# A change to a kernel

A Trainium2 kernel in raw Bass. Each change is traced through the code before it is run; then its result is given, and at the end why.

## The inputs

From the reference program:

~~~python
kernel_name = 'mk_prb_d4_jaxref_r8_e63c30'
~~~

The reference program's inputs, by name, type and shape:

~~~text
L0_attn_x: float32 [4, 1024, 128]
L0_attn_W: float32 [128, 128]
L0_attn_bias: float32 [128]
L0_ffn_W_r: float32 [128, 128]
L0_ffn_W_k: float32 [128, 128]
L0_ffn_W_v: float32 [128, 128]
L0_ffn_mu_r: float32 [128]
L0_ffn_mu_k: float32 [128]
L1_attn_qkv: float32 [128, 3, 16, 64]
L1_attn_out_w: float32 [16, 64, 128]
L1_attn_rpe_bias: float32 [16, 256]
L1_ffn_gate_w: float32 [128, 8]
L1_ffn_gate_b: float32 [8]
L1_ffn_w1: float32 [8, 128, 512]
L1_ffn_b1: float32 [8, 512]
L1_ffn_w2: float32 [8, 512, 128]
L1_ffn_b2: float32 [8, 128]
L1_ffn_ln_g: float32 [128]
L1_ffn_ln_b: float32 [128]
L2_attn_Wq: float32 [128, 128]
L2_attn_Wk: float32 [128, 128]
L2_attn_Wv: float32 [128, 128]
L2_attn_Wo: float32 [128, 128]
L2_ffn_router_w: float32 [128, 8]
L2_ffn_router_b: float32 [8]
L2_ffn_w1: float32 [8, 128, 512]
L2_ffn_b1: float32 [8, 512]
L2_ffn_w2: float32 [8, 512, 128]
L2_ffn_b2: float32 [8, 128]
L2_ffn_ow1: float32 [128, 512]
L2_ffn_ob1: float32 [512]
L2_ffn_ow2: float32 [512, 128]
L2_ffn_ob2: float32 [128]
L3_attn_conv_w: float32 [128, 1, 3]
L3_attn_maa_x: float32 [128]
L3_attn_maa_w: float32 [128]
L3_attn_maa_k: float32 [128]
L3_attn_maa_v: float32 [128]
L3_attn_maa_r: float32 [128]
L3_attn_maa_g: float32 [128]
L3_attn_maa_w1: float32 [128, 160]
L3_attn_maa_w2: float32 [5, 32, 128]
L3_attn_time_decay: float32 [128]
L3_attn_decay_w1: float32 [128, 64]
L3_attn_decay_w2: float32 [64, 128]
L3_attn_Wr: float32 [128, 128]
L3_attn_Wk: float32 [128, 128]
L3_attn_Wv: float32 [128, 128]
L3_attn_Wg: float32 [128, 128]
L3_attn_Wo: float32 [128, 128]
L3_attn_ln_w: float32 [128]
L3_attn_ln_b: float32 [128]
L3_attn_gate_w: float32 [128, 128]
L3_attn_gate_b: float32 [128]
L3_ffn_W_r: float32 [128, 128]
L3_ffn_W_k: float32 [128, 128]
L3_ffn_W_v: float32 [128, 128]
L3_ffn_mu_r: float32 [128]
L3_ffn_mu_k: float32 [128]
~~~

## The kernel

This version passes the check below. Parts that the changes do not touch are left out, as marked.

~~~python
import concourse.bass as bass
from concourse import mybir
from contextlib import ExitStack
import numpy as np
F32 = mybir.dt.float32
BF16 = mybir.dt.bfloat16
U32 = mybir.dt.uint32
I32 = mybir.dt.int32
ALU = mybir.AluOpType
ACT = mybir.ActivationFunctionType
AX = mybir.AxisListType
P = 128
B, T = 4, 1024
N = B * T
NT = N // P
TT = T // P
CH = 512
CT = CH // P
# ... lines 19 to 23 left out
    def sb(self, name, shape, dt=F32):
        return self.ctx.enter_context(self.nc.sbuf_tensor(f"{self.tag}_{name}", shape, dt))
    def ps(self, name, shape=(P, CH), dt=F32):
        return self.ctx.enter_context(self.nc.psum_tensor(f"{self.tag}_{name}", list(shape), dt))
    def sem(self, name):
        s = self.nc.alloc_semaphore(f"{self.tag}_{name}")
        self.sems.append(s)
        return s
# ... lines 32 to 35 left out
def load_columns(sp, sem, dst, src, lo=0, hi=None):
    hi = hi or src.shape[1]
# ... lines 38 to 42 left out
    ph = Phase(nc, "init")
# ... lines 44 to 66 left out
def layernorm(nc, G, tag, loads=None):
    ph = Phase(nc, tag)
    X, XNT = G["X"], G["XNT"]
    stats = ph.sb("stats", [P, NT, 6])
    mean = ph.sb("mean", [P, NT])
    half = ph.sb("half", [P, NT])
# ... lines 73 to 77 left out
    XR = G["XR"]
# ... lines 79 to 130 left out
def channel_mix(nc, G, tag, wr, wk, wv, mu_r, mu_k, attn=None):
    ph = Phase(nc, tag)
    X, XNT = G["X"], G["XNT"]
# ... lines 134 to 148 left out
        ph.sem(n) for n in names)
    with nc.Block() as block:
        @block.vector
        def _(dve):
# ... lines 153 to 157 left out
            with dve.Fori(0, B) as b:
# ... lines 159 to 177 left out
                for h in range(2):
                    c = b * 2 + h
                    dve.wait_ge(tr_done, c + 1)
                    xv = X[:, bass.ds(b * TT + h * CT, CT), :]
# ... lines 182 to 194 left out
        def _(pe):
# ... lines 196 to 199 left out
            pe.sem_inc(x_done, 2)
            with pe.Fori(0, B) as b:
# ... lines 202 to 210 left out
                for h in range(2):
                    c = b * 2 + h
                    pe.wait_ge(k2_done, c + 1)
                    pe.matmul(psr[h][:, :], wv, k2[:, h, :], start=True, stop=True).then_inc(v_done, 1)
# ... lines 215 to 221 left out
def tables(nc, G, rpe, slopes, tab1, qstack, ktail):
    ph = Phase(nc, "tab")
    K = P - 1
# ... lines 225 to 232 left out
    made, scanned, filled, cut, stored = (ph.sem(n) for n in ("made", "scanned", "filled", "cut", "stored"))
    with nc.Block() as block:
        @block.gpsimd
        def _(pool):
# ... lines 237 to 241 left out
            pool.memset(t1[:, 0:K], -30000.0).then_inc(made, 1)
        @block.vector
        def _(dve):
            dve.wait_ge(made, 1)
            dve.tensor_tensor_scan(t1[:, K:K + S], rpe, zero[:, 0:S], 0.0, ALU.add, ALU.add).then_inc(scanned, 1)
            dve.tensor_scalar(t2[:, :], dist[:, :], slopes, None, ALU.mult).then_inc(cut, 1)
            dve.wait_ge(scanned, 1)
            dve.tensor_scalar(t1[:, K + S:K + T], zero[:, S:T], t1[:, K + S - 1:K + S], None,
                              ALU.add).then_inc(filled, 1)
            dve.wait_ge(cut, 1)
            dve.tensor_copy(tail[:, 3, :], t2[:, :]).then_inc(cut, 1)
            dve.wait_ge(cut, 2)
            dve.tensor_tensor(rest[:, :], t2[:, :], tail[:, 3, :], ALU.subtract).then_inc(cut, 1)
            dve.wait_ge(cut, 3)
            dve.tensor_copy(tail[:, 4, :], rest[:, :]).then_inc(cut, 1)
            dve.wait_ge(cut, 4)
            dve.tensor_tensor(tail[:, 5, :], rest[:, :], tail[:, 4, :], ALU.subtract).then_inc(filled, 1)
        @block.sync
        def _(sp):
            sp.wait_ge(filled, 2)
            sp.dma_start(tab1, t1[:, :]).then_inc(stored, 16)
            for b in range(B):
                sp.dma_start(qstack[b * H:(b + 1) * H, 72:78, :], qtail[:, :, :]).then_inc(stored, 16)
                sp.dma_start(ktail[b * H:(b + 1) * H, :, :], tail[:, :, :]).then_inc(stored, 16)
            sp.wait_ge(stored, 16 * (1 + 2 * B))
# ... lines 267 to 295 stand in the diff
    rsum, rinv = ph.sb("rsum", [P, U]), ph.sb("rinv", [P, U])
    pS = [ph.ps(f"S{i}") for i in range(NB)]
# ... lines 298 to 458 stand in the diff
                for t in range(CT):
# ... lines 460 to 526 stand in the diff
        def _(act):
            def project_v(p, s, half):
# ... lines 529 to 656 stand in the diff
    ph.end()
def alibi_split(nc, G, wq, wk, wv, V9, qstack, kparts, scale):
    ph = Phase(nc, "a2s")
    XNT = G["XNT"]
    QF, KF, RQ, RK, vT = (ph.sb(n, [P, T]) for n in ("QF", "KF", "RQ", "RK", "vT"))
    parts = ph.sb("parts", [P, 2, 3, T], BF16)
    pQ, pK, pV, pW = (ph.ps(n, (P, T)) for n in ("Q", "K", "V", "W"))
    q_ps, k_ps, v_ps, f_sb, k_sb, v_sb, w_ps, w_sb = (
        ph.sem(n) for n in ("qps", "kps", "vps", "fsb", "ksb", "vsb", "wps", "wsb"))
    high, rest, stored, ones_set, passed = (ph.sem(n) for n in ("high", "rest", "stored", "onesset", "passed"))
    HU = V9.shape[2]
    STORES = 16 * 12
    QR, KR = qstack.shape[1], kparts.shape[1]
    with nc.Block() as block:
        @block.tensor
        def _(pe):
            with pe.Fori(0, B) as b:
                for ps, w, done in ((pQ, wq, q_ps), (pK, wk, k_ps), (pV, wv, v_ps)):
                    if ps is pQ:
                        pe.wait_ge(rest, b * 6 + 6)
                    for half in range(2):
                        ins = pe.matmul(ps[:, half * CH:(half + 1) * CH], w,
                                        XNT[:, b, 1 + half * CH:1 + (half + 1) * CH], start=True, stop=True)
                    ins.then_inc(done, 1)
                pe.wait_ge(v_sb, b + 1)
                pe.wait_ge(w_sb, b + 1)
                for j in range(TT):
# ... lines 684 to 686 left out
        def _(act):
            with act.Fori(0, B) as b:
                act.wait_ge(q_ps, b + 1)
                act.activation(QF[:, :], pQ[:, :], ACT.Copy, scale=scale).then_inc(f_sb, 1)
                act.wait_ge(k_ps, b + 1)
                act.copy(KF[:, :], pK[:, :]).then_inc(f_sb, 1)
                act.wait_ge(stored, (b + 1) * STORES)
                act.wait_ge(f_sb, b * 2 + 1)
                act.copy(parts[:, 0, 0, :], QF[:, :]).then_inc(high, 1)
                act.wait_ge(f_sb, b * 2 + 2)
                act.copy(parts[:, 1, 0, :], KF[:, :]).then_inc(high, 1)
                act.wait_ge(v_ps, b + 1)
                act.copy(vT[:, :], pV[:, :]).then_inc(v_sb, 1)
        @block.vector
        def _(dve):
            dve.sem_inc(rest, 6)
            dve.sem_inc(w_sb, 1)
            with dve.Fori(0, B) as b:
                for s, F, R in ((0, QF, RQ), (1, KF, RK)):
                    dve.wait_ge(high, b * 2 + s + 1)
                    dve.tensor_tensor(R[:, :], F[:, :], parts[:, s, 0, :], ALU.subtract).then_inc(rest, 1)
                    dve.wait_ge(rest, b * 6 + s * 3 + 7)
                    dve.tensor_copy(parts[:, s, 1, :], R[:, :]).then_inc(rest, 1)
                    dve.wait_ge(rest, b * 6 + s * 3 + 8)
                    dve.tensor_tensor(parts[:, s, 2, :], R[:, :], parts[:, s, 1, :], ALU.subtract).then_inc(rest, 1)
                dve.wait_ge(w_ps, b + 1)
                for h in range(2):
                    for g in range(4):
                        src = pW[:, h * CH:(h + 1) * CH].rearrange("p (t g u d) -> p g u t d", t=CT, g=4, u=HU)
# ... lines 716 to 723 left out
        def _(sp):
            sp.sem_inc(stored, STORES)
            with sp.Fori(0, B) as b:
                for a in range(3):
                    if a == 0:
                        sp.wait_ge(high, b * 2 + 1)
                    else:
                        sp.wait_ge(rest, b * 6 + 7 + a)
                    for c in range(3):
                        dst = bass.AP(qstack.tensor, (b * 16 * QR + a * 24 + c * 8) * T, [[QR * T, 16], [T, 8], [1, T]])
                        sp.dma_start(dst, parts[:, 0, a, :]).then_inc(stored, 16)
# ... lines 735 to 743 left out
def alibi_attention(nc, G, V9, qstack, kparts, ktail):
    ph = Phase(nc, "a2")
    HU = V9.shape[2]
    IT = V9.shape[1]
    MR = 72
    mix = G["XR"][:, :, :].rearrange("p a b -> p (a b)").rearrange("p (i t c) -> p i t c", i=IT, t=TT)
    QS = [ph.sb(f"QS{u}", [P, T], BF16) for u in range(HU)]
    KS = [ph.sb(f"KS{u}", [P, T], BF16) for u in range(HU)]
    identb, maskq, maskk = (ph.sb(n, [P, P], BF16) for n in ("identb", "maskq", "maskk"))
    Vg = ph.sb("Vg", [P, HU, TT, 32])
    NP = 4
    PT = ph.sb("PT", [P, NP, CH])
# ... lines 756 to 759 left out
    rinv = ph.sb("rinv", [P, 2, CT, HU])
    pS = [ph.ps(f"S{i}") for i in range(2)]
    pE = [ph.ps(f"E{i}") for i in range(2)]
    pO = [ph.ps(f"O{i}") for i in range(2)]
# ... lines 764 to 766 left out
    U = len(sunits)
    HELD = 3
    zeroed, consts = ph.sem("zeroed"), ph.sem("consts")
# ... lines 770 to 772 left out
    s_ps, s_max, m_all, m_ps, m_sb, m_part, m_row = (
        ph.sem(n) for n in ("sps", "smax", "mall", "mps", "msb", "mpart", "mrow"))
    e_ps, e_sb, weighed, v_sb = (ph.sem(n) for n in ("eps", "esb", "weighed", "vsb"))
    passed, passed_pe = ph.sem("passed"), ph.sem("passedpe")
    o_sb, t_ps, r_inv, t_used = (ph.sem(n) for n in ("osb", "tps", "rinvs", "tused"))
    def loops(eng, body):
        with eng.Fori(0, IT - 1) as it:
            body(it, False)
        body(IT - 1, True)
    with nc.Block() as block:
        @block.gpsimd
        def _(pool):
# ... lines 785 to 788 left out
            pool.tensor_copy(identb[:, :], G["ident"][:, :]).then_inc(consts, 1)
# ... lines 790 to 796 left out
            def values(it, u):
                pool.tensor_copy(Vg[:, u, :, 0:9], V9[:, bass.ds(it, 1), u, :, :]
                                 .rearrange("p o t d -> p (o t) d")).then_inc(v_sb, 1)
            def split(h, s):
                pool.wait_ge(m_sb, h + 1)
                pool.sem_inc(passed, 1)
                pool.tensor_copy(mrow[:, s, 0, :], minus[:, :]).then_inc(m_part, 1)
                pool.wait_ge(m_part, h * 3 + 1)
                pool.tensor_tensor(res[:, :], minus[:, :], mrow[:, s, 0, :], ALU.subtract).then_inc(m_part, 1)
                pool.wait_ge(m_part, h * 3 + 2)
                pool.sem_inc(passed, 1)
                pool.tensor_copy(mrow[:, s, 1, :], res[:, :]).then_inc(m_part, 1)
                pool.wait_ge(m_part, h * 3 + 3)
                pool.tensor_tensor(mrow[:, s, 2, :], res[:, :], mrow[:, s, 1, :], ALU.subtract).then_inc(m_row, 1)
# ... lines 811 to 823 left out
        def _(sp):
            def load(it, u):
                h = it * HU + u
                sp.dma_start(QS[u][0:MR + 6, :], bass.AP(qstack.tensor, h * (MR + 6) * T, [[T, MR + 6], [1, T]]))\
                  .then_inc(stack_in[u], 16)
                sp.dma_start(KS[u][0:MR, :], bass.AP(kparts.tensor, h * 24 * T, [[0, 3], [T, 24], [1, T]]))\
                  .then_inc(stack_in[u], 16)
                sp.dma_start(KS[u][MR:MR + 6, :], bass.AP(ktail.tensor, h * 6 * T, [[T, 6], [1, T]]))\
                  .then_inc(stack_in[u], 16)
# ... lines 833 to 937 left out
            def body(it, last):
                for u in range(HU):
                    for n, (c, j) in enumerate(eunits):
                        at = (it * HU + u) * U + n
                        off = max(0, j * P - c * CH)
                        act.wait_ge(e_ps, at + 1)
                        act.wait_ge(weighed, at + 1)
                        act.activation(PT[:, n % NP, off:CH], pE[n % 2][:, off:CH], ACT.Exp).then_inc(e_sb, 1)
                        if n == (1 if u == 0 else 0) and not (last and u == HU - 1):
                            rows(it * HU + u + 1)
# ... lines 948 to 965 left out
            def normalise(it, c):
                v = pX[1 - c][:, :].rearrange("p (t u d) -> p t u d", t=CT, u=HU)
                dve.wait_ge(t_ps, 2 * it + c + 1)
                dve.reciprocal(rinv[:, c, :, :], v[:, :, :, 8]).then_inc(r_inv, 1)
                dve.wait_ge(r_inv, 2 * it + c + 1)
                out = (mix[:, it, c * CT:(c + 1) * CT, :] if isinstance(it, int) else
                       mix[:, bass.ds(it, 1), c * CT:(c + 1) * CT, :].rearrange("p o t c -> p (o t) c"))
                dve.tensor_tensor(out.rearrange("p t (u d) -> p t u d", u=HU), v[:, :, :, 0:8],
                                  rinv[:, c, :, :].unsqueeze(3).to_broadcast([P, CT, HU, 8]), ALU.mult).then_inc(t_used, 1)
            def body(it, last):
                for u in range(HU):
                    h = it * HU + u
                    ahead = not (last and u + 2 >= HU)
                    for k in range(U):
                        if ahead:
                            maximum(h + 2, u % 2, k)
                        if u == HU - 1 and k == 6:
                            empty(it, 0, CT)
                        if u == HU - 1 and k == U - HELD:
                            empty(it, 1, U)
                    if ahead:
                        join(h + 2, u % 2)
                for c in range(2):
                    normalise(it, c)
# ... lines 990 to 996 left out
    ph = Phase(nc, "a2o")
    X = G["X"]
    mix = G["XR"][:, :, :].rearrange("p a b -> p (a b)").rearrange("p (i t c) -> p i t c", i=4 * B, t=TT)
    rows = ph.sb("rows", [P, 2, CT, 4, 32])
    mT = ph.sb("mT", [P, 2, CH])
    pT = [ph.ps(f"T{i}") for i in range(2)]
    pY = [ph.ps(f"Y{i}") for i in range(2)]
    r_sb, t_ps, t_sb, y_ps, y_sb = (ph.sem(n) for n in ("rsb", "tps", "tsb", "yps", "ysb"))
    chunks = NT // CT
# ... lines 1006 to 1008 left out
            def turn(c):
                if c >= 2:
                    pe.wait_ge(t_sb, c - 1)
                pe.wait_ge(r_sb, c + 1)
                for j in range(CT):
                    ins = pe.transpose(pT[c % 2][:, j * P:(j + 1) * P],
                                       rows[:, c % 2, j, :, :].rearrange("p g d -> p (g d)"), G["ident"][:, :])
                ins.then_inc(t_ps, 1)
# ... lines 1017 to 1051 left out
    ph = Phase(nc, tag)
    X, XNT = G["X"], G["XNT"]
# ... lines 1054 to 1067 left out
    on = ph.sb("on", [P, CT, P])
    pU = [ph.ps(f"U{i}") for i in range(3)]
    pY = [ph.ps(f"Y{i}") for i in range(2)]
    pR = ph.ps("R")
# ... lines 1072 to 1218 left out
    ph = Phase(nc, tag)
    X, XNT, XR = G["X"], G["XNT"], G["XR"]
# ... lines 1221 to 1229 left out
        ph.sb(n, [P, NT]) for n in ("eid", "rank", "valid", "inval", "spare", "slot", "scf", "gaf", "tmp"))
# ... lines 1231 to 1243 left out
    const, zeroed, scattered, loaded, stored, ob_in = (
        ph.sem(n) for n in ("const", "zeroed", "scattered", "loaded", "stored", "obin"))
# ... lines 1246 to 1248 left out
        ph.sem(n) for n in ("slots", "btps", "btsb", "up", "actup", "down", "actdown", "ytps", "ytsb", "valid"))
# ... lines 1250 to 1432 left out
def wkv(nc, G, tag, w):
    ph = Phase(nc, tag)
    X, XNT = G["X"], G["XNT"]
    HK = 8
    GN_EPS = 1e-5 * 64
    dx, x5, t5a, xa, xb = (ph.sb(n, [P, T]) for n in ("dx", "x5", "t5a", "xa", "xb"))
# ... lines 1439 to 1442 left out
    Sb = ph.sb("Sb", [P, 2, T + 1])
# ... lines 1444 to 1451 left out
    def loops(eng, body):
        with eng.Fori(0, B - 1) as b:
            body(b, False)
        body(B - 1, True)
# ... lines 1456 to 1459 left out
    with nc.Block() as block:
# ... lines 1461 to 1561 left out
        def _(act):
# ... lines 1563 to 1569 left out
            def body(b, last):
# ... lines 1571 to 1594 left out
        def _(dve):
# ... lines 1596 to 1610 left out
            def body(b, last):
# ... lines 1612 to 1657 left out
                step("g2", dve.tensor_scalar(xb[:, :], xa[:, :], w["ln_w"], w["ln_b"], ALU.mult, ALU.add))
                step("gn", dve.tensor_tensor(xa[:, :], xb[:, :], g[:, :], ALU.mult))
                dve.wait_ge(S("o_ps"), b + 1)
                xv = X[:, bass.ds(b * TT, TT), :]
# ... lines 1662 to 1665 left out
    ph = Phase(nc, "fin")
# ... lines 1667 to 1673 left out
def pack(inputs):
    a = {k: np.asarray(v) for k, v in inputs.items()}
    cols, at = [[], [], []], {}
# ... lines 1677 to 1680 left out
        at[name] = (part, sum(c.shape[1] for c in cols[part]), m.shape[1])
# ... lines 1682 to 1715 left out
    w2 = a["L3_attn_maa_w2"]
# ... lines 1717 to 1725 left out
    rows = np.stack([a["L1_ffn_ln_g"], a["L1_ffn_ln_b"], a["L2_ffn_ob2"]])
    return [np.ascontiguousarray(np.concatenate(c, 1)) for c in cols] + [np.ascontiguousarray(rows)], at
def build(nc, x, wts, rows, out, at, stages="0f1g23h"):
    with ExitStack() as ctx:
        def sb(name, shape, dt=F32):
            return ctx.enter_context(nc.sbuf_tensor(name, shape, dt))
        G = dict(X=sb("X", [P, NT, P]), XNT=sb("XNT", [P, B, TP]), XR=sb("XR", [P, NT, P]),
                 WA=sb("WA", [P, max(wts[0].shape[1], wts[2].shape[1])]), ident=sb("ident", [P, P]),
# ... lines 1734 to 1736 left out
        G["WB"] = inner.enter_context(nc.sbuf_tensor("WB", [P, wts[1].shape[1]], F32))
        def w(name, rows=P):
            part, lo, n = at[name]
            return (G["WA"], G["WB"], G["WA"])[part][0:rows, lo:lo + n]
        constants(nc, G, wts, at["rpe"][1])
        if "0" in stages:
            layernorm(nc, G, "n0")
            channel_mix(nc, G, "l0", w("L0W_r"), w("L0W_k"), w("L0W_v"), w("L0mu_r"), w("L0mu_k"), (w("W0"), w("b0")))
        layernorm(nc, G, "n1", lambda sp: sp.wait_ge(G["in1"], G["in1_n"]))
        tab1 = nc.dram_tensor("tab1", [16, P - 1 + T], F32).ap()
        qstack = nc.dram_tensor("qstack", [B * 16, 78, T], BF16).ap()
        ktail = nc.dram_tensor("ktail", [B * 16, 6, T], BF16).ap()
        tables(nc, G, w("rpe", 16), w("slopes", 16), tab1, qstack, ktail)
# ... lines 1750 to 1756 stand in the diff
            ybuf = nc.dram_tensor("slot_out", [8 * 160 + 1, P], F32).ap()
            moe_capacity(nc, G, "f2", w("rw"), w("rb", 8), w("x1"), w("xb1"), w("x2"), w("xb2"), w("ow1"), w("ob1"),
                         w("ow2"), rows, buf, ybuf)
        if "2" in stages:
            kparts = nc.dram_tensor("kparts", [B * 16, 24, T], BF16).ap()
            with nc.sbuf_tensor("V9", [P, 4 * B, 4, TT, 9], F32) as V9:
                alibi_split(nc, G, w("L2q"), w("L2k"), w("L2v"), V9, qstack, kparts, 8 ** -0.5)
                alibi_attention(nc, G, V9, qstack, kparts, ktail)
                alibi_out(nc, G, w("L2o"))
        inner.close()
        in3 = nc.alloc_semaphore("in3")
        layernorm(nc, G, "n3", lambda sp: sp.wait_ge(in3, load_columns(sp, in3, G["WA"], wts[2])))
        if "3" in stages:
            names = ("conv_w maa_x maa_w maa_k maa_v maa_r maa_g time_decay ln_w ln_b gate_b maa_w1 maa_w2 decay_w1 decay_w2 "
                     "Wr Wk Wg Wo gate_w Wv8 mean8 pick").split()
# ... lines 1772 to 1777 left out
def kernel(**inputs):
# ... lines 1779 to 1781 left out
    packed, at = pack(inputs)
# ... lines 1783 to 1789 left out
~~~

## The check

Each version is built for the chip and then run in the instruction-level simulator with its race detector on. The run must end, and the outputs must be finite and agree with the reference within bounds. A version can fail by a data race, a semaphore race, a deadlock, NaN or inf, wrong values, a read of memory that it has not written, or a refusal by the build. The simulator fills memory that was never written with NaN and refuses most reads of bytes that still belong to an earlier tile. The race detector takes semaphore waits and drains, with what follows from them, as order. Queue order serves between TensorE's matmuls and transposes, except in the row-tile case below; on another engine it does not order a compute instruction's write after an earlier compute instruction's read, whatever the distance. It also counts as data races, when nothing orders them, two engines on one PSUM bank and 32-partition quadrant, reads included; two matmuls from different row tiles of one tiling mode into one bank and quadrant; and two Pool instructions in which different Q7 cores both read or both write the same 16 partitions, the cores being counted from each operand's start partition. A wait on an engine's compute instruction covers its earlier compute instructions. Most reads of SBUF or PSUM bytes last written under another tensor's name are refused, padding included.

## Change 1, to the kernel above

~~~diff
--- before.py
+++ after.py
@@ -267,29 +267,27 @@
     ph.end()
 def attention(nc, G, wq_all, wk_all, wv_all, wo_all, tab, scale, w1, w2):
     ph = Phase(nc, "a1")
-    X, XNT = G["X"], G["XNT"]
+    X, XNT, XR = G["X"], G["XNT"], G["XR"]
     HG = 2
     D = P // HG
-    NG = wq_all.shape[1] // P
+    NG = 8
     IT = NG * B
     U = HG * TT
     K = P - 1
-    units = [(u, i) for u in range(HG) for i in range(TT)]
-    chunks = [(n, c) for n, (u, i) in enumerate(units) for c in range(i // CT + 1)]
+    chunks = [(i, c, u) for i in range(TT) for c in range(i // CT + 1) for u in range(HG)]
+    turns = [(i, u, c) for i in range(TT) for u in range(HG) for c in range(i // CT + 1)]
     R = len(chunks)
-    last = {n: k for k, (n, c) in enumerate(chunks)}
-    joined = [n for n, (u, i) in enumerate(units) if i >= CT]
+    chunk_at = {key: k for k, key in enumerate(chunks)}
+    turn_at = {key: k for k, key in enumerate(turns)}
+    JOIN = HG * (TT - CT)
+    HALF = R // 2
     NB = 3
     wq, wk, wv, wo = ph.sb("wq", [P, P]), ph.sb("wk", [P, P]), ph.sb("wv", [P, P]), ph.sb("wo", [P, P])
-    tb = ph.sb("tb", [P, HG, T])
-    xb = ph.sb("xb", [P, T])
-    Qf, Kf = ph.sb("Qf", [P, T]), ph.sb("Kf", [P, T])
-    parts = [ph.sb(f"parts{n}", [P, 3, T], BF16) for n in "qk"]
-    QS = [ph.sb(f"QS{s}", [P, HG, 2, T], BF16) for s in range(2)]
-    KS = ph.sb("KS", [P, HG, 3, T], BF16)
-    NPB = 4
-    Pb = G["XR"][:, :, :].rearrange("p (s k) d -> p s (k d)", s=NPB)
-    Sb, PT = w1.rearrange("p (n s t) -> p n s t", n=2, s=2)[:, 0], w1.rearrange("p (n s t) -> p n s t", n=2, s=2)[:, 1]
+    tb = ph.sb("tb", [P, 2, HG, T])
+    Qf, Kf = ph.sb("Qf", [P, 2, T]), ph.sb("Kf", [P, 2, T])
+    PT = ph.sb("PT", [P, 4, T])
+    S_low = w1.rearrange("p (n t) -> p n t", n=4)
+    S_high = XR[:, :, :].rearrange("p (n k) d -> p n (k d)", n=4)
     V = [w2[:, s * T:(s + 1) * T].rearrange("p (j d) -> p j d", j=TT) for s in range(2)]
     mU = [w2[:, (2 + s) * T:(3 + s) * T] for s in range(2)]
     nmax, half_max = ph.sb("nmax", [P, U]), ph.sb("halfmax", [P, 2, U])
@@ -298,161 +296,105 @@
     pT = [ph.ps(f"T{i}") for i in range(2)]
     pO = [ph.ps(f"O{i}") for i in range(2)]
     pP = ph.ps("P")
-    zeroed, w_ok, x_ok, wo_ok, cut, passed = (ph.sem(n) for n in ("zeroed", "wok", "xok", "wook", "cut", "passed"))
-    stack_a, stack_b = ph.sem("stacka"), ph.sem("stackb")
-    LA, LB, LQ = 16 * 14, 16 * 6, 16 * 8
-    tb_in, tb_ok = [ph.sem(f"tbin{u}") for u in range(HG)], [ph.sem(f"tbok{u}") for u in range(HG)]
+    zeroed, w_ok, wv_ok, wo_ok = (ph.sem(n) for n in ("zeroed", "wok", "wvok", "wook"))
+    tb_in = [ph.sem(f"tbin{s}") for s in range(2)]
     q_ps, k_ps, v_ps, q_sb, k_sb, v_sb = (ph.sem(n) for n in ("qps", "kps", "vps", "qsb", "ksb", "vsb"))
-    s_ps, s_sb, m_ok, p_sb, t_ps, t_sb_a, t_sb_d = (
-        ph.sem(n) for n in ("sps", "ssb", "mok", "psb", "tps", "tsba", "tsbd"))
-    pv_ps, o_sb, y_ps, x_sb, r_inv, n_sb = (ph.sem(n) for n in ("pvps", "osb", "yps", "xsb", "rinvs", "nsb"))
-    passed_dve, passed_pe, high = ph.sem("passeddve"), ph.sem("passedpe"), ph.sem("high")
-    on_act = [n % 3 != 1 for n, c in chunks]
-    acts = [k for k in range(R) if on_act[k]]
-    dves = [k for k in range(R) if not on_act[k]]
-    OUT = {6: 0, 7: 1}
-    EARLY = {14: 4}
-    LATE = {0: 0, 1: 1, 2: 2, 3: 3, 15: 5}
-    HIGHS = {3: 0, 5: 1}
-    TAKE = EARLY | {n + 1: j for n, j in LATE.items()}
-    def copied(k):
-        return (t_sb_a, len(acts), acts.index(k) + 1) if on_act[k] else (t_sb_d, len(dves), dves.index(k) + 1)
+    s_ps, s_sb, m_ok, p_sb, r_inv, n_sb = (ph.sem(n) for n in ("sps", "ssb", "mok", "psb", "rinvs", "nsb"))
+    passed_dve, passed_pool = ph.sem("passeddve"), ph.sem("passedpool")
+    t_ps, t_sb_a, t_sb_d, pv_ps, o_sb, y_ps, x_sb = (
+        ph.sem(n) for n in ("tps", "tsba", "tsbd", "pvps", "osb", "yps", "xsb"))
+    PROJECT = {0: 0, 1: 1, 2: 2, 3: 3, 6: 4}
+    OUT = {4: 0, 5: 1}
     def length(i):
         return (i + 1) * P
-    def span(n, c):
-        return c * CH, min((c + 1) * CH, length(units[n][1]))
-    def place(it, n):
-        return it + n // U, n % U
+    def span(i, c):
+        return c * CH, min((c + 1) * CH, length(i))
+    def soft(i, u):
+        return (S_low, S_high)[i % 4 // 2][:, i % 2 * HG + u, 0:length(i)]
+    def ahead(it, b, i):
+        return it + i // TT, (b + i // TT) % B, i % TT
     def loops(eng, body):
-        with eng.Fori(0, NG) as g:
-            with eng.Fori(0, B // 2) as h:
-                body(g * B + h * 2, 0, 3 - h * 2, h * 2 + 1)
-                body(g * B + h * 2 + 1, 1, h * 2, 2 - h * 2)
+        with eng.Fori(0, NG // 2) as g2:
+            for gp in range(2):
+                for b in range(B):
+                    body(g2, gp, b)
+    def number(g2, gp, b):
+        return g2 * (2 * B) + (gp * B + b)
     with nc.Block() as block:
         @block.sync
         def _(sp):
-            def load(g, u):
-                src = bass.AP(tab.tensor, (g * HG + u) * (K + T), [[1, P], [1, T]])
-                sp.dma_start(tb[:, u, :], src).then_inc(tb_in[u], 16)
-            def stack(p, s, bias):
-                sp.wait_ge(cut, p * 6 + 9)
+            def load(g, s):
                 for u in range(HG):
-                    rows = slice(u * D, (u + 1) * D)
-                    for n, (lo, hi) in enumerate(((0, 1), (0, 2))):
-                        sp.dma_start(QS[s][0:D, u, n, :], parts[0][rows, lo, :]).then_inc(stack_a, 16)
-                        sp.dma_start(QS[s][D:P, u, n, :], parts[0][rows, hi, :]).then_inc(stack_a, 16)
-                sp.wait_ge(cut, p * 6 + 12)
-                for u, done in ((0, stack_a), (1, stack_b)):
-                    sp.wait_ge(s_ps, p * R + R // HG * (u + 1))
-                    rows = slice(u * D, (u + 1) * D)
-                    for n, (lo, hi) in enumerate(((0, 0), (1, 1), (2, 0))):
-                        sp.dma_start(KS[0:D, u, n, :], parts[1][rows, lo, :]).then_inc(done, 16)
-                        sp.dma_start(KS[D:P, u, n, :], parts[1][rows, hi, :]).then_inc(done, 16)
-                    bias(u)
-            def group(g, end):
-                def bias(u):
-                    sp.wait_ge(s_sb, NB + (g * B + B - 1) * R + R // HG * (u + 1))
-                    load(g + 1, u)
-                for b in range(1, B + 1):
-                    stack(g * B + b, b % 2, bias if b == B and not end else lambda u: None)
-                if not end:
-                    for u in range(HG):
-                        sp.wait_ge(tb_in[u], g * 16 + 32)
-                        sp.sem_inc(tb_ok[u], B)
-            for u in range(HG):
-                load(0, u)
-            for u in range(HG):
-                sp.wait_ge(tb_in[u], 16)
-                sp.sem_inc(tb_ok[u], B)
-            stack(0, 0, lambda u: None)
-            with sp.Fori(0, NG - 1) as g:
-                group(g, False)
-            sp.sem_inc(tb_ok[0], B)
-            group(NG - 1, True)
-            sp.wait_ge(stack_a, LA * (IT + 2))
-            sp.wait_ge(stack_b, LB * (IT + 2))
+                    src = bass.AP(tab.tensor, (g * HG + u) * (K + T), [[1, P], [1, T]])
+                    sp.dma_start(tb[:, s, u, :], src).then_inc(tb_in[s], 16)
+            for s in range(2):
+                load(s, s)
+            with sp.Fori(0, NG // 2 - 1) as g2:
+                for gp in range(2):
+                    sp.wait_ge(s_sb, (number(g2, gp, 0) + B) * R + NB)
+                    load(g2 * 2 + (gp + 2), gp)
+            sp.sem_inc(tb_in[0], 32)
+            for s in range(2):
+                sp.wait_ge(tb_in[s], 16 * NG)
         @block.gpsimd
         def _(pool):
-            def weights(g):
-                pool.tensor_copy(wq[:, :], wq_all[:, bass.ds(g * P, P)])
-                pool.tensor_copy(wk[:, :], wk_all[:, bass.ds(g * P, P)]).then_inc(w_ok, B)
-            def sequence(b):
-                pool.tensor_copy(xb[:, :], XNT[:, b, 1:1 + T]).then_inc(x_ok, 1)
-            def split(p, F, n):
-                at = p * 6 + n * 3 + 6
-                pool.wait_ge(high, 2 * p + n + 1)
-                pool.tensor_tensor(F[:, :], F[:, :], parts[n][:, 0, :], ALU.subtract).then_inc(cut, 1)
-                pool.wait_ge(cut, at + 1)
-                pool.sem_inc(passed, 1)
-                pool.tensor_copy(parts[n][:, 1, :], F[:, :]).then_inc(cut, 1)
-                pool.wait_ge(cut, at + 2)
-                pool.tensor_tensor(parts[n][:, 2, :], F[:, :], parts[n][:, 1, :], ALU.subtract).then_inc(cut, 1)
-            def splits(p):
-                split(p, Qf, 0)
-                split(p, Kf, 1)
-            def group(g, end):
-                for b in range(1, B + 1):
-                    p = g * B + b
-                    pool.wait_ge(v_ps, p * 2)
-                    pool.sem_inc(passed, 1)
-                    if b == B and not end:
-                        pool.tensor_copy(wv[:, :], wv_all[:, bass.ds((g + 1) * P, P)])
-                    sequence(b % B)
-                    splits(p)
-                    if b == 1:
-                        pool.wait_ge(y_ps, (g * B + 1) * 2)
-                        pool.sem_inc(passed, 1)
-                        pool.tensor_copy(wo[:, :], wo_all[:, bass.ds(g * P, P)]).then_inc(wo_ok, B)
-                    if b == B - 1 and not end:
-                        weights(g + 1)
+            def normalise(it, i):
+                at, _, i0 = ahead(it, 0, i)
+                pool.wait_ge(r_inv, at * TT + i0 + 1)
+                pool.sem_inc(passed_pool, 1)
+                for u in range(HG):
+                    n = i0 * HG + u
+                    pool.tensor_scalar(soft(i0, u), soft(i0, u), rinv[:, n:n + 1], 1.0, ALU.mult,
+                                       ALU.mult).then_inc(n_sb, 1)
             pool.memset(wo[:, :], 0.0)
             pool.memset(mU[1], 0.0).then_inc(zeroed, 1)
-            pool.wait_ge(zeroed, 1)
-            pool.sem_inc(wo_ok, 1)
-            pool.sem_inc(stack_a, LA)
-            pool.sem_inc(stack_b, LB)
-            pool.sem_inc(cut, 6)
-            weights(0)
-            pool.tensor_copy(wv[:, :], wv_all[:, 0:P])
-            sequence(0)
-            splits(0)
-            with pool.Fori(0, NG - 1) as g:
-                group(g, False)
-            pool.sem_inc(w_ok, B)
-            group(NG - 1, True)
+            pool.tensor_copy(wq[:, :], wq_all[:, 0:P])
+            pool.tensor_copy(wk[:, :], wk_all[:, 0:P]).then_inc(w_ok, 1)
+            pool.tensor_copy(wv[:, :], wv_all[:, 0:P]).then_inc(wv_ok, 1)
+            normalise(0, 0)
+            def body(g2, gp, b):
+                it = number(g2, gp, b)
+                g = g2 * 2 + gp
+                for i in range(TT):
+                    normalise(it, i + 1)
+                    if b == 2 and i == 5:
+                        pool.wait_ge(k_ps, it * 2 + 4)
+                        pool.tensor_copy(wq[:, :], wq_all[:, bass.ds((g + 1) * P, P)])
+                        pool.tensor_copy(wk[:, :], wk_all[:, bass.ds((g + 1) * P, P)]).then_inc(w_ok, 1)
+                    if b == 3 and i == 1:
+                        pool.wait_ge(v_ps, it * 2 + 2)
+                        pool.tensor_copy(wv[:, :], wv_all[:, bass.ds((g + 1) * P, P)]).then_inc(wv_ok, 1)
+                    if b == 0 and i == 6:
+                        pool.wait_ge(y_ps, it * 2 + 2)
+                        pool.tensor_copy(wo[:, :], wo_all[:, bass.ds(g * P, P)]).then_inc(wo_ok, 1)
+            loops(pool, body)
         @block.tensor
         def _(pe):
             def project(p, b, job):
                 kind, half = divmod(job, 2)
                 if kind < 2:
-                    if job == 0:
-                        pe.wait_ge(w_ok, p + 1)
-                        pe.wait_ge(v_sb, 2 * p + 2)
-                    else:
-                        pe.wait_ge(k_sb if job == 3 else q_sb, 2 * p + (1 if half else 2))
-                    pe.sem_inc(passed_pe, 1)
                     pe.matmul(pP[:, :], (wq, wk)[kind][:, :], XNT[:, b, 1 + half * CH:1 + (half + 1) * CH],
                               start=True, stop=True).then_inc((q_ps, k_ps)[kind], 1)
                 else:
-                    if half:
-                        pe.wait_ge(v_sb, 2 * p + 3)
-                    else:
-                        pe.wait_ge(x_ok, p + 1)
-                        if isinstance(p, int) and p == 0:
-                            pe.wait_ge(k_sb, 2)
-                        else:
-                            pe.wait_ge(x_sb, 2 * p)
                     for t in range(CT):
                         i = half * CT + t
-                        ins = pe.matmul(pP[:, t * P:(t + 1) * P], xb[:, i * P:(i + 1) * P], wv[:, :], start=True, stop=True)
+                        ins = pe.matmul(pP[:, t * P:(t + 1) * P], XNT[:, b, 1 + i * P:1 + (i + 1) * P], wv[:, :],
+                                        start=True, stop=True)
                     ins.then_inc(v_ps, 1)
+            def evacuated(it, job):
+                if job == 0:
+                    pe.wait_ge(v_sb, it * 2 + 2)
+                elif job in (1, 2):
+                    pe.wait_ge(q_sb, it * 2 + 2 + job)
+                elif job == 3:
+                    pe.wait_ge(k_sb, it * 2 + 3)
+                elif job == 4:
+                    pe.wait_ge(x_sb, it * 2 + 2)
+                else:
+                    pe.wait_ge(v_sb, it * 2 + 3)
             def output(it, s, j):
                 if j == 0:
-                    if isinstance(it, int) and it == IT:
-                        pe.wait_ge(v_sb, it * 2 + 4)
-                    else:
-                        pe.wait_ge(k_sb, it * 2 + 4)
-                    pe.wait_ge(wo_ok, it + 1)
+                    pe.wait_ge(k_sb, it * 2 + 4)
                     pe.wait_ge(o_sb, it * 2 + 2)
                 else:
                     pe.wait_ge(x_sb, it * 2 + 1)
@@ -460,67 +402,85 @@
                     ins = pe.matmul(pP[:, t * P:(t + 1) * P], mU[1 - s][:, (j * CT + t) * P:(j * CT + t + 1) * P], wo[:, :],
                                     start=True, stop=True)
                 ins.then_inc(y_ps, 1)
-            def scores(it, n, s):
-                at, n0 = place(it, n)
-                s = (s + n // U) % 2
-                u, i = units[n0]
-                if n0 == 0:
-                    pe.wait_ge(stack_a, LA * at + 2 * LA)
-                if n0 == TT:
-                    pe.wait_ge(stack_b, LB * at + 2 * LB)
-                for k, (m, c) in enumerate(chunks):
-                    if m == n0:
-                        lo, hi = span(m, c)
-                        pe.wait_ge(s_sb, at * R + k + 1)
-                        for m3, q in enumerate((0, 0, 1)):
-                            ins = pe.matmul(pS[k % NB][:, 0:hi - lo], QS[s][:, u, q, i * P:(i + 1) * P],
-                                            KS[:, u, m3, lo:hi], start=(m3 == 0), stop=(m3 == 2))
-                        ins.then_inc(s_ps, 1)
-            def transposes(it, n):
-                pe.wait_ge(n_sb, it * U + n + 1)
-                for k, (m, c) in enumerate(chunks):
-                    if m == n:
-                        sem, per, nth = copied((k - 2) % R)
-                        pe.wait_ge(sem, it * per + nth + (per if k >= 2 else 0))
-                        lo, hi = span(n, c)
-                        for j in range(lo // P, hi // P):
-                            ins = pe.transpose(pT[k % 2][:, j * P - lo:(j + 1) * P - lo], Pb[:, n % NPB, j * P:(j + 1) * P],
-                                               G["ident"][:, :])
-                        ins.then_inc(t_ps, 1)
-            def values(it, n, s):
-                u, i = units[n]
-                sem, per, nth = copied(last[n])
-                pe.wait_ge(sem, it * per + nth + per)
-                if n == 0:
-                    pe.wait_ge(v_sb, it * 2 + 4)
-                if n in (0, CT):
-                    pe.wait_ge(o_sb, it * 2 + n // CT + 1)
+            def scores(it, b, i, c):
+                at, b0, i0 = ahead(it, b, i)
+                if (i0, c, 0) not in chunk_at:
+                    return
+                if i0 == 0:
+                    pe.wait_ge(q_sb, at * 2 + 2)
+                    pe.wait_ge(k_sb, at * 2 + 2)
+                lo, hi = span(i0, c)
+                for u in range(HG):
+                    k = chunk_at[i0, c, u]
+                    half = slice(u * D, (u + 1) * D)
+                    pe.wait_ge(s_sb, at * R + k + 1)
+                    pe.matmul(pS[k % NB][:, 0:hi - lo], Qf[half, b0 % 2, i0 * P:(i0 + 1) * P], Kf[half, b0 % 2, lo:hi],
+                              start=True, stop=True).then_inc(s_ps, 1)
+            def turn(it, i, u):
+                pe.wait_ge(n_sb, it * U + i * HG + u + 1)
+                for c in range(i // CT + 1):
+                    k = turn_at[i, u, c]
+                    pe.wait_ge((t_sb_a, t_sb_d)[k % 2], it * HALF + k // 2 + 1)
+                    lo, hi = span(i, c)
+                    for j in range(lo // P, hi // P):
+                        ins = pe.transpose(pT[k % 2][:, j * P - lo:(j + 1) * P - lo], soft(i, u)[:, j * P:(j + 1) * P],
+                                           G["ident"][:, :])
+                    ins.then_inc(t_ps, 1)
+            def values(it, s, i):
+                done = turn_at[i, HG - 1, i // CT] + 1
+                pe.wait_ge(t_sb_a, it * HALF + (done + 1) // 2 + 1)
+                pe.wait_ge(t_sb_d, it * HALF + done // 2 + 1)
+                if i == 0:
+                    pe.wait_ge(v_sb, it * 2 + 2)
+                if i in (0, CT):
+                    pe.wait_ge(o_sb, it * 2 + i // CT + 1)
                 for j in range(i + 1):
-                    ins = pe.matmul(pO[i // CT][u * D:(u + 1) * D, i % CT * P:(i % CT + 1) * P],
-                                    V[s][:, j, u * D:(u + 1) * D], PT[:, n % 2, j * P:(j + 1) * P],
-                                    start=(j == 0), stop=(j == i))
+                    for u in range(HG):
+                        half = slice(u * D, (u + 1) * D)
+                        ins = pe.matmul(pO[i // CT][half, i % CT * P:(i % CT + 1) * P], V[s][:, j, half],
+                                        PT[:, i % 2 * HG + u, j * P:(j + 1) * P], start=(j == 0), stop=(j == i))
                 ins.then_inc(pv_ps, 1)
-            def body(it, s, b_before, b_after):
-                for n in range(U):
-                    scores(it, n + 2, s)
-                    if n in OUT:
-                        output(it, s, OUT[n])
-                    if n in EARLY:
-                        project(it + 1, b_after, EARLY[n])
-                    transposes(it, n)
-                    if n >= 1:
-                        values(it, n - 1, s)
-                    if n in LATE:
-                        project(it + 1, b_after, LATE[n])
-                values(it, U - 1, s)
-            pe.sem_inc(s_ps, R)
-            pe.sem_inc(t_ps, R)
+            def body(g2, gp, b):
+                it = number(g2, gp, b)
+                g = g2 * 2 + gp
+                s = b % 2
+                after = (b + 1) % B
+                for i in range(TT):
+                    scores(it, b, i + 2, 0)
+                    if i in PROJECT:
+                        if b == B - 1 and PROJECT[i] == 0:
+                            pe.wait_ge(w_ok, g + 2)
+                        if b == B - 1 and PROJECT[i] == 4:
+                            pe.wait_ge(wv_ok, g + 2)
+                        evacuated(it, PROJECT[i])
+                        project(it + 1, after, PROJECT[i])
+                    if i in OUT:
+                        if b == 1 and OUT[i] == 0:
+                            pe.wait_ge(wo_ok, g + 1)
+                        output(it, s, OUT[i])
+                    turn(it, i, 0)
+                    scores(it, b, i + 2, 1)
+                    turn(it, i, 1)
+                    if i >= 1:
+                        values(it, s, i - 1)
+                evacuated(it, 5)
+                project(it + 1, after, 5)
+                values(it, s, TT - 1)
             pe.wait_ge(zeroed, 1)
+            pe.wait_ge(w_ok, 1)
+            pe.wait_ge(wv_ok, 1)
             for job in range(6):
+                if job in (1, 2):
+                    pe.wait_ge(q_sb, job)
+                elif job in (3, 4):
+                    pe.wait_ge(k_sb, job - 2)
+                elif job == 5:
+                    pe.wait_ge(v_sb, 1)
                 project(0, 0, job)
-            for n in range(2):
-                scores(0, n, 0)
+            for i in range(2):
+                scores(0, 0, i, 0)
             loops(pe, body)
+            pe.wait_ge(v_sb, IT * 2 + 2)
             for j in range(2):
                 output(IT, 0, j)
         @block.scalar
@@ -529,128 +489,119 @@
                 act.wait_ge(v_ps, 2 * p + half + 1)
                 act.copy(V[s][:, half * CT:(half + 1) * CT, :], pP[:, :].rearrange("p (k d) -> p k d", k=CT))\
                    .then_inc(v_sb, 1)
-            def project_k(p, half):
+            def project_k(p, s, half):
                 act.wait_ge(k_ps, 2 * p + half + 1)
-                act.wait_ge(cut, p * 6 + 6)
-                act.copy(Kf[:, half * CH:(half + 1) * CH], pP[:, :]).then_inc(k_sb, 1)
-            def highs(p, n):
-                act.wait_ge((q_sb, k_sb)[n], 2 * p + 2)
-                act.wait_ge(stack_a, LA * p + LA)
-                if n:
-                    act.wait_ge(stack_b, LB * p + LB)
-                act.copy(parts[n][:, 0, :], (Qf, Kf)[n][:, :]).then_inc(high, 1)
-            def exponentials(it, n):
-                at, n0 = place(it, n)
-                u, i = units[n0]
-                if i < CT:
-                    act.wait_ge(s_sb, NB + at * R + last[n0] + 1)
-                else:
-                    act.wait_ge(m_ok, at * len(joined) + joined.index(n0) + 1)
-                act.wait_ge(t_ps, at * R + last[(n0 - NPB) % U] + 1 + (R if n0 >= NPB else 0))
-                act.activation(Pb[:, n0 % NPB, 0:length(i)], Sb[:, n0 % 2, 0:length(i)], ACT.Exp,
-                               bias=nmax[:, n0:n0 + 1], scale=-1.0, accum_out=rsum[:, n0:n0 + 1]).then_inc(p_sb, 1)
-            def copies(it, n):
-                for k, (m, c) in enumerate(chunks):
-                    if m == n and on_act[k]:
-                        lo, hi = span(n, c)
-                        act.wait_ge(t_ps, it * R + R + k + 1)
-                        act.copy(PT[:, n % 2, lo:hi], pT[k % 2][:, 0:hi - lo]).then_inc(t_sb_a, 1)
+                act.copy(Kf[:, s, half * CH:(half + 1) * CH], pP[:, :]).then_inc(k_sb, 1)
+            def exponentials(it, i):
+                at, _, i0 = ahead(it, 0, i)
+                for u in range(HG):
+                    n = i0 * HG + u
+                    if i0 < CT:
+                        act.wait_ge(s_sb, NB + at * R + chunk_at[i0, 0, u] + 1)
+                    else:
+                        act.wait_ge(m_ok, at * JOIN + (i0 - CT) * HG + u + 1)
+                    act.activation(soft(i0, u), soft(i0, u), ACT.Exp, bias=nmax[:, n:n + 1], scale=-1.0,
+                                   accum_out=rsum[:, n:n + 1]).then_inc(p_sb, 1)
+            def copies(it, i):
+                for u in range(HG):
+                    for c in range(i // CT + 1):
+                        k = turn_at[i, u, c]
+                        if k % 2 == 0:
+                            lo, hi = span(i, c)
+                            act.wait_ge(t_ps, it * R + k + 1)
+                            act.copy(PT[:, i % 2 * HG + u, lo:hi], pT[0][:, 0:hi - lo]).then_inc(t_sb_a, 1)
             def empty(it, s, c):
-                act.wait_ge(pv_ps, it * U + U - CT + CT * c)
+                act.wait_ge(pv_ps, it * TT + CT * (c + 1))
                 act.copy(mU[s][:, c * CH:(c + 1) * CH], pO[c][:, :]).then_inc(o_sb, 1)
-            def body(it, s, b_before, b_after):
-                for n in range(U):
-                    if TAKE.get(n) in (2, 3):
-                        project_k(it + 1, TAKE[n] - 2)
-                    if n in HIGHS:
-                        highs(it + 1, HIGHS[n])
-                    if TAKE.get(n) in (4, 5):
-                        project_v(it + 1, 1 - s, TAKE[n] - 4)
-                    copies(it, n)
-                    exponentials(it, n + 2)
-                    if n == U - CT + 1:
+            def body(g2, gp, b):
+                it = number(g2, gp, b)
+                s = b % 2
+                for i in range(TT):
+                    if PROJECT.get(i) in (2, 3):
+                        project_k(it + 1, 1 - s, PROJECT[i] - 2)
+                    if PROJECT.get(i) == 4:
+                        project_v(it + 1, 1 - s, 0)
+                    copies(it, i)
+                    if i == CT + 1:
                         empty(it, s, 0)
+                    exponentials(it, i + 2)
                 project_v(it + 1, 1 - s, 1)
                 empty(it, s, 1)
-            act.sem_inc(p_sb, 2)
-            act.sem_inc(t_sb_a, len(acts))
+            act.sem_inc(t_sb_a, 1)
             act.sem_inc(o_sb, 2)
-            act.sem_inc(v_sb, 2)
-            act.wait_ge(zeroed, 1)
-            highs(0, 0)
             for half in range(2):
-                project_k(0, half)
-            highs(0, 1)
+                project_k(0, 0, half)
             for half in range(2):
                 project_v(0, 0, half)
-            for n in range(2):
-                exponentials(0, n)
+            for i in range(2):
+                exponentials(0, i)
             loops(act, body)
         @block.vector
         def _(dve):
             def project_q(p, s, half):
                 dve.wait_ge(q_ps, 2 * p + half + 1)
-                dve.wait_ge(cut, p * 6 + 3)
-                dve.tensor_scalar(Qf[:, half * CH:(half + 1) * CH], pP[:, :], scale, None, ALU.mult).then_inc(q_sb, 1)
-            def bias(it, n):
-                at, n0 = place(it, n)
-                u, i = units[n0]
-                L = length(i)
-                for k, (m, c) in enumerate(chunks):
-                    if m != n0:
-                        continue
-                    if i == 0:
-                        dve.wait_ge(tb_ok[u], at + 1)
-                    if c == 0:
-                        dve.wait_ge(p_sb, at * U + n0 + 1)
-                    dve.wait_ge(s_ps, at * R + R + k + 1)
+                dve.tensor_scalar(Qf[:, s, half * CH:(half + 1) * CH], pP[:, :], scale, None, ALU.mult).then_inc(q_sb, 1)
+            def bias(g2, gp, b, i, c):
+                it = number(g2, gp, b)
+                at, b0, i0 = ahead(it, b, i)
+                if (i0, c, 0) not in chunk_at:
+                    return
+                table = (gp + (i >= TT and b == B - 1)) % 2
+                if i0 == 0 and b0 == 0:
+                    dve.wait_ge(tb_in[table], g2 * 32 + (64 if gp == 1 and i >= TT else 32))
+                L = length(i0)
+                lo, hi = span(i0, c)
+                first, end = L - 1 - lo, L - hi - 1
+                for u in range(HG):
+                    n, k = i0 * HG + u, chunk_at[i0, c, u]
+                    dve.wait_ge(s_ps, at * R + k + 1)
                     dve.sem_inc(passed_dve, 1)
-                    lo, hi = span(n0, c)
-                    peak = nmax[:, n0:n0 + 1] if i < CT else half_max[:, c, n0:n0 + 1]
-                    first, end = L - 1 - lo, L - hi - 1
-                    dve.tensor_tensor_reduce(out=Sb[:, n0 % 2, lo:hi], in0=pS[k % NB][:, 0:hi - lo],
-                                             in1=tb[:, u, first:(end if end >= 0 else None):-1], scale=-1.0,
+                    peak = nmax[:, n:n + 1] if i0 < CT else half_max[:, c, n:n + 1]
+                    dve.tensor_tensor_reduce(out=soft(i0, u)[:, lo:hi], in0=pS[k % NB][:, 0:hi - lo],
+                                             in1=tb[:, table, u, first:(end if end >= 0 else None):-1], scale=-1.0,
                                              scalar=3.0e38, op0=ALU.add, op1=ALU.min, accum_out=peak).then_inc(s_sb, 1)
-                if i >= CT:
-                    dve.wait_ge(s_sb, NB + at * R + last[n0] + 1)
-                    dve.tensor_tensor(nmax[:, n0:n0 + 1], half_max[:, 0, n0:n0 + 1], half_max[:, 1, n0:n0 + 1],
-                                      ALU.min).then_inc(m_ok, 1)
-            def copies(it, n):
-                for k, (m, c) in enumerate(chunks):
-                    if m == n and not on_act[k]:
-                        lo, hi = span(n, c)
-                        dve.wait_ge(t_ps, it * R + R + k + 1)
-                        dve.tensor_copy(PT[:, n % 2, lo:hi], pT[k % 2][:, 0:hi - lo]).then_inc(t_sb_d, 1)
-            def normalise(it, n):
-                at, n0 = place(it, n)
-                x = Pb[:, n0 % NPB, 0:length(units[n0][1])]
-                dve.wait_ge(p_sb, at * U + n0 + 3)
-                dve.reciprocal(rinv[:, n0:n0 + 1], rsum[:, n0:n0 + 1]).then_inc(r_inv, 1)
-                dve.wait_ge(r_inv, at * U + n0 + 1)
-                dve.tensor_scalar(x, x, rinv[:, n0:n0 + 1], None, ALU.mult).then_inc(n_sb, 1)
+                if c == 1:
+                    dve.wait_ge(s_sb, NB + at * R + chunk_at[i0, 1, HG - 1] + 1)
+                    for u in range(HG):
+                        n = i0 * HG + u
+                        dve.tensor_tensor(nmax[:, n:n + 1], half_max[:, 0, n:n + 1], half_max[:, 1, n:n + 1],
+                                          ALU.min).then_inc(m_ok, 1)
+            def copies(it, i):
+                for u in range(HG):
+                    for c in range(i // CT + 1):
+                        k = turn_at[i, u, c]
+                        if k % 2:
+                            lo, hi = span(i, c)
+                            dve.wait_ge(t_ps, it * R + k + 1)
+                            dve.tensor_copy(PT[:, i % 2 * HG + u, lo:hi], pT[1][:, 0:hi - lo]).then_inc(t_sb_d, 1)
+            def inverse(it, i):
+                at, _, i0 = ahead(it, 0, i)
+                dve.wait_ge(p_sb, at * U + i0 * HG + HG)
+                dve.reciprocal(rinv[:, i0 * HG:i0 * HG + HG], rsum[:, i0 * HG:i0 * HG + HG]).then_inc(r_inv, 1)
             def add(it, b, j):
                 dve.wait_ge(y_ps, it * 2 + j + 1)
-                dve.sem_inc(passed_dve, 1)
                 i = b * TT + j * CT
-                xv = X[:, i:i + CT, :] if isinstance(b, int) else X[:, bass.ds(i, CT), :]
+                xv = X[:, i:i + CT, :]
                 dve.tensor_tensor(xv, xv, pP[:, :].rearrange("p (k d) -> p k d", k=CT), ALU.add).then_inc(x_sb, 1)
-            def body(it, s, b_before, b_after):
-                for n in range(U):
-                    if n in OUT:
-                        add(it, b_before, OUT[n])
-                    if TAKE.get(n) in (0, 1):
-                        project_q(it + 1, 1 - s, TAKE[n])
-                    bias(it, n + 2)
-                    normalise(it, n + 1)
-                    copies(it, n)
+            def body(g2, gp, b):
+                it = number(g2, gp, b)
+                s = b % 2
+                for i in range(TT):
+                    inverse(it, i + 1)
+                    bias(g2, gp, b, i + 2, 0)
+                    if i in OUT:
+                        add(it, (b - 1) % B, OUT[i])
+                    if PROJECT.get(i) in (0, 1):
+                        project_q(it + 1, 1 - s, PROJECT[i])
+                    copies(it, i)
+                    bias(g2, gp, b, i + 2, 1)
             dve.sem_inc(s_sb, NB)
-            dve.sem_inc(t_sb_d, len(dves))
-            dve.wait_ge(zeroed, 1)
+            dve.sem_inc(t_sb_d, 1)
             for half in range(2):
                 project_q(0, 0, half)
-            for n in range(2):
-                bias(0, n)
-            normalise(0, 0)
+            for i in range(2):
+                bias(0, 0, 0, i, 0)
+            inverse(0, 0)
             loops(dve, body)
             for j in range(2):
                 add(IT, B - 1, j)
@@ -1750,7 +1701,8 @@
         if "f" in stages:
             moe_top2(nc, G, "f1", w("gw1"), w("gb1", 8), w("w1"), w("b1"), w("w2"), w("b2", 8), rows)
         if "1" in stages:
-            attention(nc, G, w("L1q"), w("L1k"), w("L1v"), w("L1o"), tab1, 64 ** -0.5, w("w1"), w("w2"))
+            q, k, v, o = (G["WA"][:, at[n][1]:at[n][1] + 1152] for n in ("L1q", "L1k", "L1v", "L1o"))
+            attention(nc, G, q, k, v, o, tab1, 64 ** -0.5, w("w1"), w("w2"))
         layernorm(nc, G, "n2", lambda sp: sp.wait_ge(G["in2"], G["in2_n"]))
         if "g" in stages:
             buf = nc.dram_tensor("slots", [8 * 160 + N, P], F32).ap()
~~~

### Trace

1. The diff, in order.
   - Setup: `NG = 8`, chunk order `(i, c, u)`, turn order `(i, u, c)`, R = 24, HALF = 12, JOIN = 8. `tb`, `Qf` and `Kf` gain a slot axis, `PT` becomes an own tile, and the scores live in `S_low` (w1) and `S_high` (XR). `xb`, `parts`, `QS` and `KS` go.
   - Semaphores: `tb_in` is per slot. `cut`, `high`, `stack_a`, `stack_b`, `x_ok`, `tb_ok` and the starting increments of `v_sb`, `p_sb`, `s_ps`, `t_ps` go.
   - sync: table loads only, plus `sp.sem_inc(tb_in[0], 32)`.
   - gpsimd: normalises in place and loads weights.
   - tensor: fp32 scores on 64-row halves, `evacuated`, a shorter `output`, a new body.
   - scalar and vector: new exponentials, copies, biases and inverses.
   - build: weight views of 1152 columns.

2. Space. `tb` grows 8 KiB, `Qf` and `Kf` 8 KiB, and `PT` adds 16 KiB. The removed tiles give back 4 + 12 + 16 + 12 = 44 KiB. The total shrinks.

3. Score banks. Could two row tiles meet in one bank? Chunks k and k+1 have different u, but sit in banks k%3 and (k+1)%3. Chunk k reuses the bank of chunk k-3 after `pe.wait_ge(s_sb, at * R + k + 1)`. With NB = 3 preset, that means chunk k-3 has been read by VectorE. The wait orders them.

4. Soft slots. `soft(i+2)` reuses the slot of i-2. VectorE writes it after `s_ps` of scores(i+2), which PE issues after turn(i-1), hence after the transposes of i-2. The in-place Exp waits on `s_sb` or `m_ok`. The in-place Pool multiply waits on `r_inv`, whose reciprocal waited on `p_sb`. Turn(i) waits on `n_sb`. The chain is complete, and it also covers `rinv`, `rsum`, `nmax` and `half_max` for the next trip. Pool touches SBUF only.

5. Transposes. Even k goes to pT[0] and ScalarE, odd k to pT[1] and VectorE. At it = 0, k = 2 the wait is `t_sb_a` >= 2, which is the preset 1 plus copy 0. PT slot i%2 is rewritten by copies(i), which wait for turn(i), issued after values(i-2). Across trips, values(it-1, 7) precedes turn(it, 0) on PE. Values(i) waits for `done` copies: for i = 4, done is 12, so both semaphores must reach 7 at it = 0. Closed.

6. pO. The u halves accumulate alternately, but write partitions 0-63 and 64-127. The Trainium skill's PSUM page makes the zero region bank × written quadrants, so one `start` leaves the other half's bits alone. Reuse waits on `o_sb` >= 2it+1 and 2it+2, preset 2, so the previous trip's empties are done.

7. pP in the body, at it = 0. Job 0 waits `v_sb` >= 2 (prologue). Jobs 1 and 2 wait `q_sb` >= 3 and 4, job 3 waits `k_sb` >= 3, output 0 waits `k_sb` >= 4 and `o_sb` >= 2, output 1 waits `x_sb` >= 1, job 4 waits `x_sb` >= 2, and job 5 waits `v_sb` >= 3. Each but the `o_sb` wait names the reader of the previous contents. A middle trip, it = 10: output 0 waits `k_sb` >= 24. The prologue gives 2 and project_k for it 0..10 gives 22, total 24. It passes.

8. Weights. `wq` and `wk` are replaced at b = 2 after `k_ps` >= 2it+4, which is job 3 of that trip. PE waits `w_ok` >= g+2 at b = 3. `wv` waits `v_ps` >= 2it+2. `wo` waits both outputs of b = 0, and PE waits `wo_ok` >= g+1 at b = 1. The first outputs use the zeroed `wo` and `mU[1]`, covered by `zeroed`. These close.

9. Table counts. Each load adds 32. VectorE waits 32(g2+1), or 32·g2+64 at the change from an odd group to the next. The last trip asks 160 on `tb_in[0]`: four loads give 128, the `sem_inc` 32. The count is met.
   Can the `sem_inc` stand in for a load? Sync issues load(6, 0) after group 4, then waits `s_sb` >= 24·24+3, issues load(7, 1) and increments `tb_in[0]` without waiting for load(6, 0). VectorE's wait for 128, for at = 24, comes after `s_sb` has already reached 579. So 96 + 32 could meet it before load(6, 0) lands. This is a possible semaphore race near trip 23. A whole group lies between that load's issue and the wait, so in practice it has landed.

10. The tail on PE. After the loop come `pe.wait_ge(v_sb, IT * 2 + 2)` and `output(IT, 0, j)`. `v_sb` totals 2 + 64 = 66, and the wait asks 66, so it passes.
   Then output with j = 0 executes `pe.wait_ge(k_sb, it * 2 + 4)` with it = 32, asking 68. Who raises `k_sb`? Only `act.copy(Kf[...]).then_inc(k_sb, 1)`. The prologue does it twice. The body does it at i = 2 and i = 3, so twice per trip, over 4·2·4 = 32 trips: 64. The total is 66, and no `sem_inc(k_sb, ...)` exists.
   The removed lines branched here: for `it == IT` the wait was on `v_sb`, and only the other trips used `k_sb`. The branch went and the call stayed.

11. Does anything else lift `k_sb` past 66? `k_ps` itself ends at 2 + 64 = 66, so no further project_k could run. PE stops there, `y_ps` never reaches 2·32+1, and VectorE's `add(IT, B - 1, 0)` waits for ever. The block cannot end.

12. Weighing. The hang at the end of attention is certain on every schedule: 68 is asked and 66 can arrive. The `tb_in[0]` increment is an earlier but only possible fault, and a detector that counts it would report a semaphore race first. The forecast is a deadlock at PE's final `output(IT, 0, 0)`.

Verdict before the run: it deadlocks (chance of passing: 3 in 100).

### Result

The version failed with a semaphore race.

~~~text
SemaphoreRace: DVE (I-14031) waits for semaphore $106 a1_tbin0 >= 128, which can be met by SP (I-1788) (incremented it to 112), SP (I-1795) (incremented it to 128) and also by SP (I-1821) (incremented it to 160): on hardware the wait may pass after either.
~~~

## Trying a fix

Step 9 found this race: VectorE's wait for 128 on `a1_tbin0` should count the loads behind SP I-1788 and I-1795, but I-1821, `sp.sem_inc(tb_in[0], 32)`, can stand in for them. Step 10's wait, 68 asked of 66 on `k_sb`, is mended too.

~~~diff
--- before.py
+++ after.py
@@ -334,7 +334,7 @@
                     sp.wait_ge(s_sb, (number(g2, gp, 0) + B) * R + NB)
                     load(g2 * 2 + (gp + 2), gp)
-            sp.sem_inc(tb_in[0], 32)
             for s in range(2):
                 sp.wait_ge(tb_in[s], 16 * NG)
+            sp.sem_inc(tb_in[0], 32)
         @block.gpsimd
         def _(pool):
@@ -395,5 +395,6 @@
             def output(it, s, j):
                 if j == 0:
-                    pe.wait_ge(k_sb, it * 2 + 4)
+                    if not (isinstance(it, int) and it == IT):
+                        pe.wait_ge(k_sb, it * 2 + 4)
                     pe.wait_ge(o_sb, it * 2 + 2)
                 else:
~~~

Sync now sees all four slot-0 loads land at 128 before it adds 32, so the increment follows everything VectorE's wait counts, and the last wait still gets 160. PE's final output keeps its waits for `v_sb` >= 66 and `o_sb` >= 66, both reachable, and skips only the impossible one. The remaining risk is that the last group's weight copy reads columns 1024 to 1151 of each view, whose contents rest on left-out packing. Chance of passing: 84 in 100.

The patched version passed the check.

The run confirms that the two hunks together pass the check; neither was tested alone, and the patched version was not run on a chip. Putting the increment behind the slot-0 loads cures the race, and only SP's tail is reordered. The `k_sb` guard drops an unreachable wait. The forecast's "of each view" is false: `wo` stops at column 1023, since its copy uses `bass.ds(g * P, P)` with g at most 7.

## Why change 1 failed

The deciding rule is the check's: two different sets of increments must not be able to meet one wait. The `sem_inc` is safe once it is ordered after the increments that the wait counts, or after the wait itself; here it is ordered after neither. Before the change SP waited on `tb_in` and signalled VectorE through a separate `tb_ok`, raised by SP alone. On a chip an early pass could read group 4's table, because the DMA page of the Trainium skill makes the full count the only proof of landing. About four trips separate the load's issue from the wait, so harm is permitted but improbable; not run.

The trace in hindsight. Step 9 found the race with the right numbers, then weakened it: "A whole group lies between that load's issue and the wait, so in practice it has landed." Elapsed time is not order, and the check fails on a wait that different increments can meet.

Step 12 then ranked this as "only possible" behind the hang, although it saw that a detector would report the race first. The missing order is in the code on every schedule, and VectorE's wait stands in trip 23, before the tail after trip 31. It should have been ranked first.

The hang of steps 10 and 11 recounts correctly, but the failing run stopped earlier and did not show it. The patched version skips that wait at `it == IT`; what it needs there, the last read of `pP`, is already covered by `pe.wait_ge(v_sb, IT * 2 + 2)`.

To carry over. When a bare `sem_inc` stands in for a missing load on a semaphore that DMAs also raise, check for each wait that does not count it that it is ordered after that wait, or after the increments that the wait counts. A wait for those DMAs' full count on the engine that issues the `sem_inc` is one way to give the second order.
